# A change to a kernel

A Trainium2 kernel in Tile. Each change is traced through the code before it is run; then its result is given, and at the end why.

## The inputs

From the reference program:

~~~python
kernel_name = 'mk_gnn_resnorm_d1_gnn_r8_8e77fd'
~~~

The reference program's inputs, by name, type and shape:

~~~text
x: float32 [12500, 128]
src: int32 [412500]
dst: int32 [412500]
edge_attr_64: float32 [412500, 64]
L0_gnn_Wn: float32 [128, 128]
L0_gnn_bn: float32 [128]
L0_gnn_Wq: float32 [128, 128]
L0_gnn_bq: float32 [128]
L0_gnn_Wk: float32 [128, 128]
L0_gnn_bk: float32 [128]
L0_gnn_Wv: float32 [128, 128]
L0_gnn_bv: float32 [128]
L0_gnn_We: float32 [64, 128]
L0_gnn_be: float32 [128]
L0_gnn_A1: float32 [384, 128]
L0_gnn_b1: float32 [128]
L0_gnn_A2: float32 [128, 8]
L0_gnn_b2: float32 [8]
L0_gnn_gamma: float32 [128]
L0_gnn_beta: float32 [128]
~~~

## The kernel

This version passes the check below. Parts that the changes do not touch are left out, as marked.

~~~python
from contextlib import ExitStack
import numpy as np
import concourse.bass as bass
import concourse.tile as tile
from concourse import bass_isa, mybir
from concourse._compat import with_exitstack
from concourse.masks import make_identity
FP = mybir.dt.float32
BF = mybir.dt.bfloat16
I32 = mybir.dt.int32
U8 = mybir.dt.uint8
HF = mybir.dt.float16
AF = mybir.ActivationFunctionType
ALU = mybir.AluOpType
AX = mybir.AxisListType
PSUM = bass.MemoryType.PSUM
DRAM = bass.MemoryType.DRAM
P = 128
D = 128
DE = 64
H = 8
EPS = 1e-5
SLOPE = 0.2
NB = 7
GT = 8
CG = 4
BLKS = 6
MORE = 2
# ... lines 29 to 36 stand in the diff
WIDTH = 15
BLK = 3
HOLD = 7
LATE = 3
R = 4
WR = 260
CH = 104
class Plan:
    def __init__(self, n, e, nb, groups):
        self.n, self.e, self.nb, self.groups = n, e, nb, groups
        at = lambda c: groups * c // 403
        ends = [at(part[-1]) for part in PARTS]
        self.parts = list(zip([0] + ends[:-1], ends))
        def means(g0, g1):
            return [
                (min(e, g1 * GT * P) - g0 * GT * P) * max(0, -(-(n - b) // nb)) / n
                for b in range(nb)
            ]
        self.tiles = [
# ... lines 56 to 62 stand in the diff
        self.fill = [
            [min(most, -(-int(most * P - m + 4.5 * m**0.5) // P)) for m in means(*part)]
            for part in self.parts[:TABS]
        ]
        self.lo = [[(most - f) * P for f in fill] for fill in self.fill]
        self.gate = max(
            g for g in range(self.parts[0][1])
            if all(m + 4.5 * m**0.5 <= lo for m, lo in zip(means(0, g), self.lo[0]))
        )
        self.rounds = []
        for p, (g0, g1) in enumerate(self.parts):
            t0 = 0
            for g in map(at, PARTS[p][:-1]):
                t = int(min(m - 4.4 * m**0.5 for m in means(g0, g)) // P) - t0
                assert t > 0
                self.rounds.append((p, g, t0, t))
# ... lines 79 to 87 stand in the diff
            else:
                lo = first + np.array(self.lo[p] + [0]) if p < TABS else first
                out += [lo, first + full + np.array([0] * self.nb + [self.trash])]
        return np.array(out, np.float32)
def general(
    ctx, tc, n_edges, x, xT, src, dst, ea, WqT, WkT, WeT, Wv, Wn, A1, A2, bq, bk, be, bv, bn, b1,
    b2, gamma, beta, out,
):
    nc = tc.nc
    nb = x.shape[1]
    rows = P * nb
    T = src.shape[1]
    G = T // GT
    HALF = GT * P // 2
    const = ctx.enter_context(tc.tile_pool(name="gconst", bufs=1))
    dram = ctx.enter_context(tc.tile_pool(name="gdram", bufs=1, space=DRAM))
    tq = dram.tile([rows, D], FP, name="tq")
    tk = dram.tile([rows, D], FP, name="tk")
    tv = dram.tile([rows, D], FP, name="tv")
    acc = [dram.tile([rows + P, D], FP, name=f"acc{r}") for r in range(R)]
    srcI = const.tile([P, T], I32)
    nc.sync.dma_start(out=srcI, in_=src)
    nc.vector.tensor_scalar(srcI, srcI, rows - 1, None, op0=ALU.min)
    dstI = const.tile([P, T], I32)
    nc.sync.dma_start(out=dstI, in_=dst)
    ident = const.tile([P, P], FP)
    make_identity(nc, ident)
    below = const.tile([P, P], FP)
    nc.gpsimd.memset(below, 1.0)
    nc.gpsimd.affine_select(
        out=below, in_=below, compare_op=ALU.is_gt, fill=0.0, base=0,
        pattern=[[-1, P]], channel_multiplier=1,
    )
    spare = const.tile([P, 1], FP)
    nc.gpsimd.iota(spare, pattern=[[0, 1]], base=rows, channel_multiplier=1,
                   allow_small_or_imprecise_dtypes=True)
    eps = const.tile([P, 1], FP)
    nc.vector.memset(eps, EPS)
    def row_bcast(ap, n, name):
        t = const.tile([P, n], FP, name=name)
        nc.scalar.dma_start(out=t, in_=ap.to_broadcast([P, n]))
        return t
    b2_b = row_bcast(b2.rearrange("h o -> o h"), H, "b2_b")
    gamma_b = row_bcast(gamma, D, "gamma_b")
    beta_b = row_bcast(beta, D, "beta_b")
    A2s = const.tile([D, H], FP)
    nc.scalar.dma_start(out=A2s, in_=A2)
    We2 = const.tile([P, 2, D], FP)
    with tc.tile_pool(name="gprep", bufs=1) as prep, tc.tile_pool(
        name="gnodes", bufs=3
    ) as nodes, tc.tile_pool(name="gpprep", bufs=1, space=PSUM) as pprep, tc.tile_pool(
        name="gpnode", bufs=4, space=PSUM
    ) as pnode:
        zero = prep.tile([P, (nb + 1) * D], FP)
        nc.gpsimd.memset(zero, 0.0)
        for r in range(R):
            if r == 0:
                nc.scalar.dma_start(out=acc[0][rows:, :], in_=zero[:, :D])
            else:
                nc.scalar.dma_start(
                    out=acc[r].rearrange("(p b) d -> p (b d)", p=P), in_=zero
                )
        W, WeS, bias = first_layer(nc, prep, pprep, WqT, WkT, WeT, Wv, Wn, A1, bq, bk, be, bv, bn, b1)
        nc.vector.memset(We2, 0.0)
        nc.vector.tensor_copy(We2[0:DE, 0, :], WeS[0:DE, :])
        nc.vector.tensor_copy(We2[DE:P, 1, :], WeS[DE:P, :])
        Wf = W.rearrange("k s d -> k (s d)")
        for g in range(nb // NB):
            xt = nodes.tile([D, NB, P], FP)
            nc.sync.dma_start(out=xt, in_=xT[:, g * NB : (g + 1) * NB, :])
            ns = nodes.tile([P, 4, NB, D], FP)
            for j in range(NB):
                pn = pnode.tile([P, 4 * D], FP)
                nc.tensor.matmul(pn, xt[:, j, :], Wf, start=True, stop=True)
                nc.vector.tensor_add(
                    ns[:, :, j, :],
                    pn.rearrange("p (s d) -> p s d", s=4),
                    bias,
                )
            for s, t in enumerate((tq, tk, tv, acc[0][:rows, :])):
# ... lines 168 to 181 left out
    with tc.tile_pool(name="gea", bufs=3) as eap, tc.tile_pool(
        name="ggath", bufs=3
    ) as gp, tc.tile_pool(name="ghid", bufs=4) as hp, tc.tile_pool(
        name="gph", bufs=5, space=PSUM
    ) as php, tc.tile_pool(name="gpsc", bufs=2, space=PSUM) as pscp:
        for c0 in range(0, G, CG):
# ... lines 188 to 192 left out
            for gi in range(ng):
# ... lines 194 to 199 left out
                for h in range(2):
                    ph = php.tile([D, HALF], FP)
                    nc.tensor.matmul(ph, We2[:, h, :], eat[:, gi, :], start=True, stop=False)
                    for i in range(GT // 2):
                        for n, t in enumerate((qg, kg)):
# ... lines 205 to 208 left out
                    low = hp.tile([D, HALF], FP)
                    nc.scalar.activation(low, ph, AF.Copy, scale=SLOPE)
                    hm = hp.tile([D, HALF], FP)
                    nc.vector.tensor_tensor(hm, ph, low, op=ALU.max)
# ... lines 213 to 229 left out
    t0 = n_edges // P
# ... lines 231 to 248 left out
    with tc.tile_pool(name="gvg", bufs=3) as vp, tc.tile_pool(
        name="gsel", bufs=2 * GT + 2
    ) as sp, tc.tile_pool(name="gscr", bufs=2) as scrp, tc.tile_pool(
        name="gidx", bufs=3
    ) as ip, tc.tile_pool(name="gso", bufs=3) as op_, tc.tile_pool(
        name="gpT", bufs=4, space=PSUM
    ) as pTp, tc.tile_pool(name="gpo", bufs=4, space=PSUM) as pop:
# ... lines 256 to 290 left out
        def back(g, vg, sels, idx):
            so = op_.tile([P, GT, D], FP)
            for q in range(GT // 4):
                po = pop.tile([P, 4, D], FP)
# ... lines 295 to 312 left out
    with tc.tile_pool(name="gfin", bufs=2) as fp, tc.tile_pool(name="gst", bufs=4) as stp:
        for g in range(nb // NB):
# ... lines 315 to 318 left out
            for r in range(R):
                nc.sync.dma_start(
                    out=parts[:, r, :, :],
                    in_=acc[r][:rows, :].rearrange("(p b) d -> p b d", p=P)[:, bl, :],
# ... lines 323 to 329 left out
def first_layer(nc, prep, pprep, WqT, WkT, WeT, Wv, Wn, A1, bq, bk, be, bv, bn, b1):
# ... lines 331 to 339 left out
    for i, b in enumerate((bq, bk, be)):
# ... lines 341 to 410 left out
):
    nc = tc.nc
    nb = plan.nb
    T = src.shape[1]
    G = T // GT
    NBK = nb + 1
    EG = GT * P
    const = ctx.enter_context(tc.tile_pool(name="const", bufs=1))
# ... lines 419 to 423 left out
    atab = [dram.tile([P, nb, D], FP, name=f"atab{r}") for r in range(NR)]
    rtab = [dram.tile([plan.rows, WR], FP, name=f"rtab{k}") for k in range(TABS)]
# ... lines 426 to 443 left out
    for j, part in enumerate((1.0, -1.0)):
# ... lines 445 to 453 left out
    for j, part in enumerate((1.0, -1.0)):
# ... lines 455 to 473 left out
    fmax = max(plan.tiles[k] - plan.cap // P + max(plan.fill[k]) for k in range(TABS))
# ... lines 475 to 481 left out
    def fill(k, n):
        b, top = 0, plan.tiles[k]
        while b < nb:
# ... lines 485 to 487 left out
            a = plan.cap // P - plan.fill[k][b]
# ... lines 489 to 491 left out
    def fill_piece(k, b, m, a, f, source=None):
        cap = plan.cap
        piece = nc.sync.dma_start(
            out=rtab[k][b * cap : (b + m) * cap, :]
# ... lines 496 to 501 left out
        if k == 0 and source is None:
            tc.declare_no_dep(piece, group="rows0.0", reason="rows that no record has reached")
# ... lines 504 to 526 left out
    with tc.tile_pool(name="prep", bufs=1) as prep, tc.tile_pool(
        name="pprep", bufs=1, space=PSUM
    ) as pprep, tc.tile_pool(name="pnode", bufs=4, space=PSUM) as pnode:
# ... lines 530 to 552 left out
        for to, of in ((Wqh, W), (bias_qh, bias)):
            nc.vector.tensor_copy(to, of[:, 0:4:3, :])
    power = const.tile([P, nb], FP)
    bad = const.tile([P, 4 + 2 * NR], FP)
# ... lines 557 to 566 left out
    def edges(tmp, c, size):
# ... lines 568 to 575 left out
        first = tmp.tile([size, 1], FP, name="first")
        nc.vector.tensor_scalar(
            first[:m, :], dI[:m, 0:1], float(nb * P - SPAN - 1), 0.0,
# ... lines 579 to 581 left out
        nc.vector.tensor_scalar(db[:m, :], dI[:m, :], first[:m, :], None, op0=ALU.subtract)
        nc.sync.dma_start(out=dtab[g0:g1, :], in_=db[:m, :])
        dl = tmp.tile([size, EG], BF, name="dl")
        nc.vector.tensor_scalar(dl[:m, :], dI[:m, :], first[:m, :], None, op0=ALU.subtract)
        row = tmp.tile([size, 1], I32, name="row")
        nc.vector.tensor_scalar(row[:m, :], first[:m, :], 3.0, None, op0=ALU.mult)
# ... lines 588 to 590 left out
        yield
        nc.vector.tensor_reduce(mm[:m, 1, c : c + 1], dl[:m, :], AX.X, ALU.min)
        nc.sync.dma_start(out=start[:, g0:g1], in_=stab[g0:g1, :].rearrange("g o -> o g"))
        yield
        q = tmp.tile([P, size * GT], FP, name="q")
        qm, sm = q[:, : m * GT], sI[:, : m * GT]
        nc.vector.tensor_scalar(
            qm, sm, 1.0 / nb, 0.5 / nb - 0.5, op0=ALU.mult, op1=ALU.add
        )
        nc.vector.tensor_scalar(qm, qm, 1.5 * 2.0**23, None, op0=ALU.add)
        nc.vector.tensor_scalar(qm, qm, 1.5 * 2.0**23, None, op0=ALU.subtract)
        yield
        nc.vector.tensor_copy(srcl[:, ts], qm)
        pad = tmp.tile([P, size * GT], FP, name="pad")
        nc.vector.tensor_scalar(
            pad[:, : m * GT], sm, nb * P - 0.5, float(nb), op0=ALU.is_gt, op1=ALU.mult
        )
        yield
        nc.vector.scalar_tensor_tensor(qm, qm, -float(nb), sm, op0=ALU.mult, op1=ALU.add)
        bf = blk[:, ts]
        nc.vector.tensor_add(bf, qm, pad[:, : m * GT])
        bg = bf.rearrange("p (g t) -> p g t", t=GT)
        tw = tmp.tile([P, size * GT], BF, name="tw")
        nc.vector.memset(tw, 0.0)
        tg = tw[:, : m * GT].rearrange("p (g t) -> p g t", t=GT)
        for d in range(1, GT):
            if d % 2:
                yield
            same = tmp.tile([P, size, GT], BF, name="same")
            nc.vector.tensor_tensor(
                same[:, :m, d:], bg[:, :, d:], bg[:, :, : GT - d], op=ALU.is_equal
            )
            nc.vector.tensor_add(tg[:, :, d:], tg[:, :, d:], same[:, :m, d:])
        nc.vector.tensor_copy(twin[:, ts], tw[:, : m * GT])
    with tc.tile_pool(name="tmp", bufs=1) as tmp:
        for _ in edges(tmp, 0, CH):
            pass
    def spans():
        lim = const.tile([P, 2], FP)
        for i, (op, most) in enumerate(((ALU.max, SPAN - 1.0), (ALU.min, 0.0))):
            nc.vector.tensor_reduce(lim[:, i : i + 1], mm[:, i, :], AX.X, op)
            sign = 1.0 if op == ALU.max else -1.0
            nc.vector.tensor_scalar(
                bad[:, i : i + 1], lim[:, i : i + 1], sign, -sign * most, op0=ALU.mult, op1=ALU.add
            )
    node = const.tile([P, 1], FP)
    nc.vector.tensor_scalar(node, iotaP, 1.0 / 3, -1.0 / 3, op0=ALU.mult, op1=ALU.add)
    nc.vector.tensor_scalar(node, node, 1.5 * 2.0**23, None, op0=ALU.add)
    nc.vector.tensor_scalar(node, node, 1.5 * 2.0**23, None, op0=ALU.subtract)
    spare = const.tile([P, 1], FP)
    nc.vector.tensor_scalar(
        spare, node, SPAN - 0.5, -512.0, op0=ALU.is_gt, op1=ALU.mult
    )
    nc.vector.tensor_add(node, node, spare)
    above = const.tile([P, P], BF)
    nc.gpsimd.memset(above, 1.0)
    nc.gpsimd.affine_select(
        out=above, in_=above, compare_op=ALU.is_gt, fill=0.0, base=0,
        pattern=[[1, P]], channel_multiplier=-1,
    )
    rest = const.tile([P, P], BF)
    nc.vector.tensor_scalar(rest, above, -1.0, 1.0, op0=ALU.mult, op1=ALU.add)
    making = ctx.enter_context(ExitStack())
    def far(name, bufs, **k):
        return making.enter_context(tc.tile_pool(name=name, bufs=bufs, side="right", **k))
    one = far("one", 1)
    eap = far("ea", 3)
    dsp = far("dst", 2)
    wp = far("win", 2)
    kvp = far("kvs", 5)
    lp = far("plc", 2)
    ixp = far("idx", 6)
    rp = far("rec", 6)
    pkvp = far("pkv", 1, space=PSUM)
    pcp = far("pcn", 1, space=PSUM)
    late = {}
    qp = pool("qs", 3)
    slp = pool("sl", 7)
    rowp = pool("row", 2)
    op_ = pool("oht", 3)
# ... lines 671 to 677 stand in the diff
    pscp = pool("psc", 1, space=PSUM)
    psmp = pool("psm", 2, space=PSUM)
    pair = [None]
    data, ids, ohds, ohs, few, ats, idxs = {}, {}, {}, {}, {}, {}, {}
    firsts = []
    pcs = {}
    ready, made_rows = {}, [1]
    masks, placed, lims = {}, {}, {}
    last_rounds = [r for r, q in enumerate(plan.rounds) if q[1] == plan.parts[q[0]][1]]
    for t in sorted({plan.rounds[r][3] for r in last_rounds}):
        placed[t] = const.tile([P, t], FP, name=f"placed{t}")
        nc.gpsimd.iota(placed[t], pattern=[[1, t]], base=-t * P, channel_multiplier=t,
                       allow_small_or_imprecise_dtypes=True)
    def begin(p):
        pcs[p] = pcp.tile([P, 4 * P], FP, name="pc")[:, :NBK]
        nc.tensor.matmul(
            pcs[p], ident[0:NP, p : p + 1].to_broadcast([NP, P]), firsts[0], start=True,
            stop=False, skip_group_check=True,
        )
    def make(p):
        g0, g1 = plan.parts[p]
        mine = [r for r, q in enumerate(plan.rounds) if q[0] == p]
        gates = {plan.rounds[r][1]: r for r in mine}
        def load(g):
            if g >= G:
                return
            if g % 2 == 0:
                m = min(2, G - g)
                eat = eap.tile([P, 2, EG // 2], FP)
                nc.sync.dma_start(out=eat[:, :m, :], in_=ea[:, g : g + m, :])
                pair[0] = eat
            eat = pair[0][:, g % 2, :]
            ready[g] = made_rows[0]
            row = nc.values_load(
                start[0:1, g : g + 1], engines=[mybir.EngineType.SP],
                skip_runtime_bounds_check_because="starts are held within the table on the chip",
            )
            kvs = kvp.tile([P, 2 * D], BF)
            nc.sync.dma_start(
                out=kvs,
                in_=kvtab.rearrange("n (s w) -> (n s) w", s=3)[bass.ds(row, P), :],
            )
            data[g] = eat, kvs
        def load_ids(g):
            if g >= G or g % 2:
                return
            m = min(2, G - g)
            dstb = dsp.tile([P, 2, EG], U8)
            nc.sync.dma_start(
                out=dstb[:, :m, :].rearrange("p g e -> p (g e)"),
                in_=dtab[g : g + m, :].rearrange("g e -> (g e)")[None, :]
                .to_broadcast([P, m * EG]),
            )
            flat = dstb.rearrange("p g e -> p (g e)")
            ids[g] = flat[:, : EG + P if m > 1 else EG], 0
            ids[g + 1] = flat[:, EG - P : 2 * EG], 1
        def onehots(g):
            if g >= G:
                return
            oh = lp.tile([P, 2, NBK, 4], BF)
            nc.vector.tensor_tensor(
                oh,
                blk[:, g * GT : (g + 1) * GT]
                .rearrange("p (h o t) -> p h o t", h=2, o=1).to_broadcast([P, 2, NBK, 4]),
                iotaE[:, :NBK, :].rearrange("p (o b) t -> p o b t", o=1)
                .to_broadcast([P, 2, NBK, 4]),
                op=ALU.is_equal,
            )
            few[g] = lp.tile([P, NBK], BF, name="few")
            with nc.allow_low_precision("counts of up to eight"):
                nc.vector.tensor_reduce(
                    few[g], oh.rearrange("p h b t -> p b h t"), AX.XY, ALU.add
                )
            row, first = ids.pop(g)
            wide = wp.tile([P, 3, 3 * P + 2], BF, name="ohd")
            for r in (slice(0, 3),) if g + 1 < G or first else (slice(0, 2), slice(2, 3)):
                to = wide[:, r, : 3 * P]
                cols = slice(3 * P * r.start, min(3 * P * r.stop, row.shape[1]))
                if r.start:
                    to = to[:, :, : cols.stop - cols.start]
                nc.vector.tensor_scalar(to, row[:, cols], node, None, op0=ALU.is_equal)
            ohds[g] = [
                wide[:, t // 3, t % 3 * P : t % 3 * P + P] for t in range(first, first + GT)
            ]
            ohs[g] = oh
        def count(g, m):
            nc.tensor.matmul(
                pcs[p + (g >= g1)], m, few[g], start=False, stop=False, skip_group_check=True
            )
        def before(g):
            if g >= G:
                return
            if g == g1:
                ended(gates[g])
                begin(p + 1)
            elif g in gates:
                certain(gates[g])
            if p == 0 and g == plan.gate:
                gated()
            count(g, above)
        def masked(g):
            if g >= G:
                return
            ats[g] = one.tile([P, GT, NBK], FP, name="ats")
            nc.vector.tensor_tensor(
                ats[g].rearrange("p (h t) b -> p h t b", h=2),
                pcs[p + (g >= g1)].rearrange("p (o q b) -> p o q b", o=1, q=1)
                .to_broadcast([P, 2, 4, NBK]),
                ohs.pop(g).rearrange("p h b t -> p h t b"), op=ALU.mult,
            )
        def places(g):
            if g >= G:
                return
            pos = lp.tile([P, GT], FP)
            nc.vector.tensor_reduce(pos, ats.pop(g), AX.X, ALU.add)
            idx = ixp.tile([P, GT], I32)
            nc.vector.scalar_tensor_tensor(
                idx, pos, float(plan.rows - GT), twin[:, g * GT : (g + 1) * GT],
                op0=ALU.min, op1=ALU.add,
            )
            idxs[g] = idx
        def after(g):
            if g < G:
                count(g, rest)
                few.pop(g)
        def rows(g, j):
            (eat, kvs), ohd = data[g], ohds[g]
            pk = pkvp.tile([P, 2, 2, 2 * D], FP, name="pkv")
            for i in range(2):
                for h in range(2):
                    t = h * (GT // 2) + j + i
                    nc.tensor.matmul(
                        pk[:, i, h, :], ohd[t], kvs,
                        start=(h == 0), stop=False,
                    )
            for i in range(2):
                nc.tensor.matmul(
                    pk[:, i, :, :D], eat[:, (j + i) * P : (j + i + 1) * P], WeS,
                    start=False, stop=True,
                )
            return pk
        def evacuate(g, j, pk):
            rec = rp.tile([P, 2, 2, WR], FP)
            nc.scalar.activation(rec[:, :, :, : 2 * D], pk, AF.Copy)
            nc.scalar.activation(
                rec[:, :, :, 2 * D :],
                srcl[:, g * GT : (g + 1) * GT]
                .rearrange("p (h t o) -> p t h o", h=2, o=1)[:, j : j + 2, :, :]
                .to_broadcast([P, 2, 2, WR - 2 * D]),
                AF.Copy,
            )
            for h in range(2):
                for i in range(2):
                    t = h * (GT // 2) + j + i
                    nc.gpsimd.nop()
                    one_tile = nc.gpsimd.indirect_dma_start(
                        out=rtab[p % TABS][:, :],
                        out_offset=bass.IndirectOffsetOnAxis(ap=idxs[g][:, t : t + 1], axis=0),
                        in_=rec[:, i, h, :], in_offset=None,
                    ).ins
                    at = sum(plan.rounds[r][1] <= g for r in mine)
                    for k in range(at + 1):
                        tc.declare_no_dep(
                            one_tile, group=f"rows{p}.{k}", reason="rows of their own"
                        )
                    for k in range(at):
# ... lines 844 to 849 stand in the diff
        def limits(g):
            if p == 0 and g == plan.gate:
                names = {"low": NP + 2 * mine[-1]}
            elif g in gates:
                row = NP + 2 * gates[g]
                names = {"low": row, "high": row + 1} if g == g1 else {"low": row}
            else:
                return
            lims[p] = [one.tile([P, NBK], FP, name=name) for name in names]
            for lim, row in zip(lims[p], names.values()):
                nc.sync.dma_start(out=lim, in_=bounds[row : row + 1, :].to_broadcast([P, NBK]))
# ... lines 861 to 882 stand in the diff
                masks[r][:, : nb * t].rearrange("p (b t) -> p b t", t=t),
                placed[t].rearrange("p (o t) -> p o t", o=1).to_broadcast([P, nb, t]),
                over[:, :nb].rearrange("p (b o) -> p b o", o=1).to_broadcast([P, nb, t]),
                op=ALU.is_ge,
            )
        if p == 0:
            firsts.append(const.tile([NP, NBK], FP, name="firsts"))
            nc.sync.dma_start(out=firsts[0], in_=bounds[:NP, :])
            for g in range(4):
                load_ids(g)
                load(g)
            onehots(0)
            begin(0)
            before(0)
            masked(0)
            places(0)
        for g in range(g0, g1):
            yield
            load(g + 4)
            load_ids(g + 3)
            limits(g + 4)
            pk = rows(g, 0)
            after(g)
            onehots(g + 1)
            yield
            evacuate(g, 0, pk)
            yield
            before(g + 1)
            yield
            pk = rows(g, 2)
            masked(g + 1)
            yield
            evacuate(g, 2, pk)
            idxs.pop(g)
            places(g + 1)
            data.pop(g)
            ohds.pop(g)
            yield
        if p == NP - 1:
            ended(gates[g1])
    units = []
    for p, (*_, t) in enumerate(plan.rounds):
        wide = max(1, min(BLK, WIDTH // t))
        units += [
            (p, list(range(b, min(b + wide, nb))), t) for b in range(0, nb, wide)
        ]
    NU = len(units)
    ref = const.tile([P, NU + 1], FP)
    nc.vector.memset(ref, 3e38)
    sums = const.tile([P, NU], FP)
    nc.vector.memset(sums, 0.0)
    refs = const.tile([P, nb], FP)
    last = [NU]
    turns = [0]
    state = {}
    def spare_buffer(i):
        j = i - (NU - sum(p == NR - 1 for p, _, _ in units))
        return int(j >= 0 and j % (BLKS + MORE) % (BLKS // MORE + 1) == BLKS // MORE)
    def lags(p, nk):
        L, e = 2 * nk, 1
        turn = 11 if nk > 3 else 12
        if p == NR - 1:
            return last_lags(nk)
        f = L + 4 + 3 * e
        return dict(
            every=max(8, L), lead=turn + 8, sources=-turn - 2 - e, turn=-turn,
            turned=-turn + 1 + e, spread=-turn + 3 + 2 * e, q=-9, onehot=-1 - e, sloped=1,
            leaky=2, scores=L + 1, above=L + 2 + e, heads=L + 3 + 2 * e, maxima=f, maximum=f + 1,
            reference=f + 2 + e, weights=f + 3 + e, old=f - 1, lowered=f + 6 + e,
            select=f + 1 + e, weigh=f + 3 + e, add=f + 5 + e, total=f + 4 + e + L,
            store=f + 7 + e + L,
        )
    def last_lags(nk):
        L, e = 2 * nk, int(nk > 3)
        turn, f = 12 + e, L + 6 + e
        return dict(
            every=max(6, L), lead=22 + 3 * e, sources=-turn - 3, turn=-turn, turned=-turn + 2,
            spread=-turn + 5, q=-9, onehot=-2, sloped=1, leaky=2, scores=L + 1, above=L + 3,
            heads=L + 5, maxima=f, maximum=f + 1, reference=f + 2 + e, weights=f + 3 + e,
            old=f - 1, lowered=f + 6 + e, select=f + 1 + e, weigh=f + 3 + e, add=f + 5 + e,
            total=f + 4 + e + L, store=f + 7 + e + L,
        )
    def sums_of(bp):
        plans, s0, first, free, done, starts, ends = [], 19, None, ([], []), [], {}, {}
# ... lines 967 to 973 stand in the diff
            held = MORE if mine is free[1] else BLKS
            load_at = mine[-held] + 1 if len(mine) >= held else 0
            lead = o["lead"] if p in starts or p == 0 else o["lead"] + LATE
            s0 = max(s0, load_at + lead - 1)
            if first is not None:
                s0 = max(s0, first - o["maxima"])
            if len(done) > 1:
                s0 = max(s0, done[-2] + 1 - o["heads"])
            load_at = max(load_at, s0 - lead)
            mine.append(s0 + o["total"] - 1)
            done.append(s0 + o["total"])
            first = s0 + o["maxima"] + 2 * nk
            starts.setdefault(p, load_at)
            ends[p] = load_at
            plans.append((nt, nk, s0, load_at, o))
        steps = {}
        def do(step, fn, *args, late=0):
            steps.setdefault(max(int(step // 1), 0), []).append((late + step % 1, fn, args))
        def load(i):
# ... lines 993 to 998 stand in the diff
                in_=rtab[p % TABS][bs[0] * cap : (bs[0] + m) * cap, :]
                .rearrange("(u c) w -> u c w", u=m)[:, t0 * P : (t0 + t) * P, :]
                .rearrange("u (p t) w -> p u (t w)", p=P),
            ).ins
# ... lines 1003 to 1008 stand in the diff
            bs = units[i][1]
            qs = qp.tile([P, BLK, 2, D], HF, name="qs")
            nc.sync.dma_start(
                out=qs[:, : len(bs), :, :].rearrange("p b s d -> p b (s d)"),
                in_=qtab[:, bs[0] : bs[-1] + 1, :],
            )
            state[i]["qs"] = qs
        def sources(i):
            st, nt = state[i], plans[i][0]
            st["sl"] = slp.tile([P, TM], BF, name="sl")
            p, bs, t = units[i]
            if p not in masks:
                nc.vector.tensor_copy(st["sl"][:, :nt], st["rt"][:, :nt, 2 * D])
                return
            nc.vector.scalar_tensor_tensor(
                st["sl"][:, :nt], masks[p][:, bs[0] * t : (bs[-1] + 1) * t], -1e30,
                st["rt"][:, :nt, 2 * D], op0=ALU.mult, op1=ALU.add,
            )
        def turn(i):
            st, nt = state[i], plans[i][0]
            st["pT"] = late.get("turn", pscp).tile([P, 4 * P], FP, name="psc")
            nc.tensor.matmul(
                st["pT"][:nt, :P], st["sl"][:, :nt], identB, start=True, stop=True
            )
        def turned(i):
            st, nt = state[i], plans[i][0]
            st["slT"] = scp.tile([TM, P], U8, name="slT")
            nc.scalar.activation(st["slT"][:nt, :], st.pop("pT")[:nt, :P], AF.Relu)
        def put(i):
            st, nt = state[i], plans[i][0]
            st["row"] = srow.tile([TM, P], U8, name="row")
            nc.scalar.dma_start(out=st["row"][:nt, :], in_=st.pop("slT")[:nt, :])
        def spread(i):
            st, nt = state[i], plans[i][0]
            st["rowB"] = late.get("row", rowp).tile([P, TM * P], U8, name="rowB")
            nc.sync.dma_start(
                out=st["rowB"][:, : nt * P],
                in_=st.pop("row")[:nt, :].rearrange("t e -> (t e)")[None, :]
                .to_broadcast([P, nt * P]),
            )
        def onehot(i, t0, n, k):
            st = state[i]
            st["oh"][k] = op_.tile([P, 4 * P], BF, name="ohT")
            _, bs, t = units[i]
            for u in range(t0 // t, (t0 + n - 1) // t + 1):
                a, b = max(t0, u * t), min(t0 + n, (u + 1) * t)
                nc.vector.tensor_scalar(
                    st["oh"][k][:, (a - t0) * P : (b - t0) * P], st["rowB"][:, a * P : b * P],
                    iotaP, power[:, bs[u] : bs[u] + 1], op0=ALU.is_equal, op1=ALU.mult,
                )
        def hidden(i, t0, c, n, k):
            st = state[i]
            oh = st["oh"].pop(k)
            turns[0] += 1
            ph = (late["ph"] if late and turns[0] % 4 > 1 else php).tile(
                [D, 4 * P], FP, name="ph"
            )
            for j in range(n):
                nc.tensor.matmul(
                    ph[:, j * P : (j + 1) * P], st["rt"][:, t0 + j, :D], ident,
                    is_transpose=True, start=(j == 0), stop=False,
                )
            t, j0 = units[i][2], t0
            while j0 < t0 + n:
                j1 = min(t0 + n, (j0 // t + 1) * t)
                cols = slice((j0 - t0) * P, (j1 - t0) * P)
                for s in range(2):
                    nc.tensor.matmul(
                        ph[:, cols], st["qs"][:, j0 // t, s, :], oh[:, cols], start=False,
                        stop=(s == 1 and j1 == t0 + n),
                    )
                j0 = j1
            st["hm"][k] = hp.tile([D, 4 * P], FP, name="hm")
            st["ph", k] = ph
        def sloped(i, t0, c, n, k):
            hm = state[i]["hm"][k][:, : n * P]
            nc.scalar.activation(hm, state[i]["ph", k][:, : n * P], AF.Copy, scale=SLOPE)
        def leaky(i, t0, c, n, k):
            hm, ph = state[i]["hm"][k][:, : n * P], state[i].pop(("ph", k))
            nc.vector.tensor_tensor(hm, ph[:, : n * P], hm, op=ALU.max)
        def slices(m):
            return min(4, m), [(j, min(4, m - j)) for j in range(0, m, 4)]
        def scores(i, t0, m):
            st = state[i]
            sw, sl = slices(m)
            psc = pscp.tile([P, 4 * P], FP, name="psc")
            for q, (j, n) in enumerate(sl):
                nc.tensor.matmul(
                    psc[32 * q : 32 * q + 32, : n * P], A2s, st["hm"].pop(q)[:, : n * P],
# ... lines 1098 to 1100 left out
            st["z"] = psc, [(0, 32 * full, sw)] + [
                (32 * q, 32 * q + 32, n) for q, (_, n) in enumerate(sl) if q >= full
# ... lines 1103 to 1111 left out
        def heads(i, t0, m):
# ... lines 1113 to 1116 left out
            z = st.pop("z")
# ... lines 1118 to 1133 left out
        def maximum(i):
            st = state[i]
            psS = st["psS"]
            nc.tensor.matmul(
                psS[:, :P], st.pop("mx").to_broadcast([P, P]), ident, start=True, stop=True
# ... lines 1139 to 1149 left out
        def weights(i):
            st, nt, u = state[i], plans[i][0], i
            st["w"] = scp.tile([P, TM], FP, name="w")
            nc.scalar.activation(
                st["w"][:, :nt], st.pop("S")[:, :nt], AF.Exp, bias=ref[:, u : u + 1],
# ... lines 1155 to 1166 left out
        def weigh(i, t0, n):
            st = state[i]
            ohs = st["sel"].pop(t0)
# ... lines 1170 to 1185 left out
                state[i]["by"] = scp.tile([P, BLK], FP, name="by")
# ... lines 1187 to 1190 left out
        def add(i, t0, n):
            st, t = state[i], units[i][2]
            ohw = st["sel"].pop(t0)
# ... lines 1194 to 1199 left out
        def total(i):
            st, (p, bs, _) = state[i], units[i]
            m, psS = len(bs), st.pop("psS")
# ... lines 1203 to 1208 left out
            old, by = st["old"], st.pop("by")
# ... lines 1210 to 1214 left out
        def store(i):
            p, bs, _ = units[i]
            nc.sync.dma_start(
                out=atab[p][:, bs[0] : bs[-1] + 1, :], in_=state.pop(i)["old"][:, : len(bs), :]
            )
        def pieces(i):
            at = list(range(0, plans[i][0], 4)) + [plans[i][0]]
            return list(zip(at[:-1], at[1:]))
        for i, (nt, nk, s0, load_at, o) in enumerate(plans):
# ... lines 1224 to 1230 left out
            for k, (c, c1) in enumerate(pieces(i)):
# ... lines 1232 to 1237 left out
            do(s0 + o["above"], above_zero, i)
# ... lines 1239 to 1245 left out
            for j, t0 in enumerate(range(0, nt, 4)):
# ... lines 1247 to 1252 left out
        tail = plans[NU - sum(p == NR - 1 for p, _, _ in units)][3]
        closing(bp, do, tail, s0 + o["weights"], s0 + o["store"])
        order = lambda at: [(fn, args) for _, fn, args in sorted(at, key=lambda x: x[0])]
        return [order(steps.get(s, [])) for s in range(max(steps) + 1)], [
            max(starts[p] - HOLD, ends[p - 1] + 1) if p else 0 for p in range(NR)
        ]
    def closing(bp, do, s0, s1, s2):
# ... lines 1260 to 1272 left out
        def put_x(g):
            t = gb.pop(("x", g)).rearrange("p a b w -> p (a b w)")
# ... lines 1275 to 1326 left out
        def fetch(st):
            bl = st["bl"]
            rt = bp.tile([P, TM, WR], FP, name="rt").rearrange("p t w -> p (t w)")
            for k, (name, of) in enumerate((("hs", htab), ("part", atab[NR - 1]), ("xs", xtab))):
# ... lines 1331 to 1371 left out
        def stats(st, k):
# ... lines 1373 to 1380 left out
            for n, name in enumerate(("sum", "dif", "rstd", "off")):
# ... lines 1382 to 1409 left out
        def at(s, t, fn, *args):
            if 0 <= t < ng:
                do(s, fn, groups[t], *args)
        first = s1 + 8
        for t in range(-2, ng + 3):
            s = first + t
            at(s, t + 2, fetch)
            at(s, t + 1, diagonals)
            at(s, t - 1, gained)
            at(s, t + 1, joined)
            at(s, t - 1, added)
            at(s, t, stats, 1)
            at(s, t - 3, scales, 2)
            at(s, t - 3, normed, "o", 2)
            at(s, t, spread, 1)
            at(s, t, root, 1)
            at(s, t - 2, stats, 2)
            at(s, t, scales, 1)
            at(s, t - 2, spread, 2)
            at(s, t, normed, "n1", 1)
            at(s, t - 2, root, 2)
            at(s, t - 3, leave)
# ... lines 1432 to 1434 left out
        for name, bufs in (("xq", 2), ("nq", 1), ("eq", 1))
    )
    empties(np_)
    def powers(g, q):
        most = power[:, g * NB : (g + 1) * NB]
        less = np_.tile([P, NB], FP, name="least")
        nc.vector.tensor_reduce(most, q, AX.X, ALU.max)
        nc.vector.tensor_reduce(less, q, AX.X, ALU.min)
        yield
        nc.vector.scalar_tensor_tensor(
            most, less, -1.0, most, op0=ALU.mult, op1=ALU.max
        )
        nc.vector.tensor_scalar(most, most, 2.0**-70, None, op0=ALU.max)
        bits = most.bitcast(I32)
# ... lines 1449 to 1453 left out
        nc.vector.tensor_scalar(most, most, 2.0**-14, None, op0=ALU.mult)
# ... lines 1455 to 1459 left out
    def parts3(to, rest, half):
        most = len(to) - 1
        for s in range(most + 1):
            nc.scalar.activation(to[s], rest, AF.Copy)
            yield
            if s < most:
# ... lines 1466 to 1470 left out
    def tables():
# ... lines 1472 to 1482 left out
        for i, (kv, g) in enumerate(jobs):
            load_x(i + 1)
            xt = xts.pop(i)
# ... lines 1486 to 1522 left out
    def covered():
        most = np_.tile([1, G], FP, name="most")
        g = 0
        while g < G:
# ... lines 1527 to 1529 left out
            nc.vector.memset(most[:, g:h], float(3 * NB * P * ready.get(g, ng) - P))
            g = h
        nc.vector.tensor_tensor(most, start, most, op=ALU.subtract)
        nc.vector.tensor_reduce(bad[0:1, 2 + 2 * NR : 3 + 2 * NR], most, AX.X, ALU.max)
    begun, free_at = [], 0
    for p, (_, g, _, t) in enumerate(plan.rounds):
# ... lines 1536 to 1538 left out
    with tc.manual_schedule():
# ... lines 1540 to 1544 left out
        ):
            pieces = list(fill(k, 2))
            fills += [
                (i0 + (i1 - i0) * j // len(pieces), (k, *piece, source))
                for j, piece in enumerate(pieces)
# ... lines 1550 to 1554 left out
        for i, _ in enumerate(_ for p in range(NP) for _ in make(p)):
            while fills and fills[-1][0] <= i:
                fill_piece(*fills.pop()[1])
# ... lines 1558 to 1574 left out
            while r + 1 < NR and i >= 6 * begun[r + 1]:
                r += 1
            if r + 1 < NR:
# ... lines 1578 to 1589 left out
        for name, of, bufs, k in (
            ("blk", "blk2", MORE, {}), ("end", "end", 4, {}), ("gamma", "gam", 1, {}),
            ("row", "row2", ROWS, {}), ("ph", "ph2", 2, dict(space=PSUM)),
            ("turn", "trn", 1, dict(space=PSUM)),
        ):
# ... lines 1595 to 1598 left out
def kernel_body(tc, n, n_edges, x, xT, src, dst, dst_g, bounds, xN, *rest):
    nc = tc.nc
    plan = Plan(n, n_edges, x.shape[1], src.shape[1] // GT)
    with tc.tile_pool(name="flag", bufs=1) as fpool:
# ... lines 1603 to 1605 left out
        other = nc.values_load(flag[0:1, 0:1], min_val=0, max_val=1)
        with tc.If(other > 0):
            with ExitStack() as ctx:
                general(ctx, tc, n_edges, x, xT, src, dst, *rest)
def kernel(**inputs):
    import concourse.bacc as bacc
    from concourse.bass_utils import run_bass_kernel_spmd as run
    a = {k.replace("L0_gnn_", ""): np.asarray(v) for k, v in inputs.items()}
    n, d = a["x"].shape
    e = a["src"].shape[0]
    nb = -(-n // (P * NB)) * NB
# ... lines 1617 to 1619 left out
    def padded(v, rows, fill=0):
        o = np.full((rows, *v.shape[1:]), fill, v.dtype)
# ... lines 1622 to 1648 left out
    for name, v in ins.items():
        v = np.ascontiguousarray(v)
# ... lines 1651 to 1659 left out
    r = run(nc, [arrays], core_ids=[0])
    return r.results[0]["out_0"].reshape(P * nb, d)[:n]
~~~

## The check

Each version is built for the chip and then run in the instruction-level simulator with its race detector on. The run must end, and the outputs must be finite and agree with the reference within bounds. A version can fail by a data race, a semaphore race, a deadlock, NaN or inf, wrong values, a read of memory that it has not written, or a refusal by the build. The simulator fills memory that was never written with NaN and refuses most reads of bytes that still belong to an earlier tile. Tile gives a tile its slot at its first write; tiles of one tag take their slots in the order in which the code first writes them, while other ready work may be reordered; a deadlock over slots is found when the kernel is built.

## Change 1, to the kernel above

~~~diff
--- before.py
+++ after.py
@@ -29,8 +29,9 @@
 ROWS = 3
 XA = 3
 SPAN = 42
-PARTS = (74, 127, 166, 200), (260, 300, 330), (377, 403)
+PARTS = (74, 113, 142), (189, 227), (274, 301, 323), (363,), (403,)
 NP = len(PARTS)
+ABOVE = (0, 0, 0, 0, 9)
 NR = sum(map(len, PARTS))
 PACE = 11.2
 TABS = 2
@@ -56,7 +57,9 @@
             max(-(-int(np.ceil(m + 4.4 * m**0.5)) // P) for m in means(*part))
             for part in self.parts
         ]
-        most = max(self.tiles)
+        most = max(t + above for t, above in zip(self.tiles, ABOVE))
+        for p, above in enumerate(ABOVE):
+            assert not above or above >= self.tiles[p - TABS] + ABOVE[p - TABS]
         self.cap = most * P
         self.trash = GT * P
         self.rows = nb * self.cap + self.trash
@@ -79,9 +82,11 @@
                 t0 += t
             self.rounds.append((p, g1, t0, self.tiles[p] - t0))
     def bounds(self):
-        first = np.arange(self.nb + 1) * self.cap
-        out = [first] * NP
+        at = np.arange(self.nb + 1)
+        starts = [at * self.cap + P * t * (at < self.nb) for t in ABOVE]
+        out = starts[:]
         for p, g, t0, t in self.rounds:
+            first = starts[p]
             full = np.array([(t0 + t) * P] * self.nb + [0])
             if g < self.parts[p][1]:
                 out += [first + full, first + self.cap]
@@ -671,7 +676,7 @@
     zp_ = pool("z", 1)
     scp = pool("sc", 3)
     oldp = pool("old", 3)
-    maskp = pool("mask", 1)
+    maskp = pool("mask", 2)
     selp = pool("sel", 2)
     srow = pool("srow", 3, space=DRAM)
     php = pool("ph", 2, space=PSUM)
@@ -844,6 +849,11 @@
                         tc.declare_no_dep(
                             one_tile, group=f"loads{p}.{k}", reason="tiles that are full"
                         )
+                    if ABOVE[p]:
+                        for k in range(len(PARTS[p - TABS])):
+                            tc.declare_no_dep(
+                                one_tile, group=f"loads{p - TABS}.{k}", reason="other tiles"
+                            )
                     tc.add_to_no_dep_group(f"rows{p}.{at}", one_tile)
                     if p == 0 and g < plan.gate:
                         tc.declare_no_dep(one_tile, group="fill0", reason="not up to there yet")
@@ -861,22 +871,17 @@
         def worst(a, b, to, c):
             nc.vector.tensor_tensor(to, a, b, op=ALU.subtract)
             nc.vector.tensor_reduce(bad[:, c : c + 1], to, AX.X, ALU.max)
-        def counted():
-            runf = one.tile([P, NBK], FP, name="run")
-            nc.vector.tensor_copy(runf, pcs[p])
-            return runf
         def gated():
-            runf = counted()
-            worst(runf, lims.pop(p)[0], runf, 3 + 2 * NR)
+            low = lims.pop(p)[0]
+            worst(pcs[p], low, low, 3 + 2 * NR)
         def certain(r):
-            runf = counted()
-            worst(lims.pop(p)[0], runf, runf, 2 + 2 * r)
+            low = lims.pop(p)[0]
+            worst(low, pcs[p], low, 2 + 2 * r)
         def ended(r):
-            runf = counted()
-            pcs.pop(p)
+            run = pcs.pop(p)
             low, over = lims.pop(p)
-            worst(low, runf, low, 2 + 2 * r)
-            worst(runf, over, over, 3 + 2 * r)
+            worst(low, run, low, 2 + 2 * r)
+            worst(run, over, over, 3 + 2 * r)
             t = plan.rounds[r][3]
             masks[r] = maskp.tile([P, nb * max(placed)], BF, name="mask")
             nc.vector.tensor_tensor(
@@ -967,7 +972,7 @@
         for p, bs, t in units:
             nt = len(bs) * t
             nk = -(-nt // 4)
-            o = lags(p, nk)
+            o = lags(p, max(nk, 3))
             if plans:
                 s0 += plans[-1][4]["every"]
             mine = free[spare_buffer(len(plans))]
@@ -993,6 +998,7 @@
             r, bs, t = units[i]
             cap, n, m = plan.cap, plans[i][0], len(bs)
             p, _, t0, _ = plan.rounds[r]
+            t0 += ABOVE[p]
             rt = (late["blk"] if spare_buffer(i) else bp).tile([P, TM, WR], FP, name="rt")
             rows_in = nc.sync.dma_start(
                 out=rt[:, :n, :].rearrange("p (u t) w -> p u (t w)", u=m),
@@ -1003,6 +1009,9 @@
             of_part = [k for k, q in enumerate(plan.rounds) if q[0] == p]
             for k in range(of_part.index(r) + 1, len(of_part)):
                 tc.declare_no_dep(rows_in, group=f"rows{p}.{k}", reason="tiles that are full")
+            if p + TABS < NP and ABOVE[p + TABS]:
+                for k in range(len(PARTS[p + TABS])):
+                    tc.declare_no_dep(rows_in, group=f"rows{p + TABS}.{k}", reason="other tiles")
             tc.add_to_no_dep_group(f"loads{p}.{of_part.index(r)}", rows_in)
             state[i] = dict(rt=rt, hm={}, oh={}, sel={})
         def load_q(i):
~~~

### Trace

**Step 1. The diff, hunk by hunk.**
- `PARTS` goes from three parts and nine rounds to five parts (0-142, 142-227, 227-323, 323-363, 363-403) and ten rounds. `ABOVE` is new.
- `most`/`cap`: row capacity per block in `rtab`, plus an assert.
- `bounds`: part starts shift by `P*ABOVE[p]`.
- `maskp`: SBUF pool, 1 to 2 buffers.
- `evacuate`: part 4's scatters are declared independent of part 2's loads.
- `counted()` removed: tag "run" in `one` goes, and VectorE reads PSUM tile "pc" directly.
- `lags(p, max(nk, 3))`: step offsets only.
- `load`: `t0 += ABOVE[p]`, and part 2's loads are declared independent of `rows4.*`.

**Step 2. Does the plan build?** A size near n=12000, e=412000 gives 403 groups and nb=98, and is used below as a working case. The largest blocks hold a fraction 123/12000 = 0.01025.
- Part 0: 145408 edges, m=1490, +4.4·38.6 = 1660, under 1664, so 13 tiles.
- Part 1: m=892, 1024 just reached, 8 tiles.
- Part 2: m=1008, 1147, 9 tiles.
- Part 3: m=420, 510, 4 tiles. Part 4: m=413, 4 tiles.

The assert for p=4 asks 9 >= tiles[2]+ABOVE[2] = 9, which holds. `most = max(13, 8, 9, 4, 9+4) = 13`. Every count lands just under a tile edge, which supports the assumed size.

**Step 3. Rounds.** Part 0: 648/128 gives 5 tiles at 74; 1025/128 gives 8 at 113, so t=3; last t=5. Part 1: 3, 5. Part 2: 3, 2, 4. Part 3: 4. Part 4: 4. `assert t > 0` holds for each intermediate round. Single-round parts skip the inner loop over `PARTS[p][:-1]` and get t0=0. `placed` has keys 4 and 5, and the mask tile is 98·5·2 = 980 bytes.

**Step 4. Do the bounds rows still index right?** `out` has NP=5 starts and then two per round, 25 rows. `limits` reads `NP + 2*gates[g]`, at most 23, and the high row 24. `firsts` is [5, NBK], and `ident[0:NP, p:p+1]` selects row p. `bad` has 4+2·10 = 24 columns; the last used is 3+20 = 23. `out = starts[:]` is a copy, so appends do not alter `starts`. The trash entry is unshifted through `(at < self.nb)`, so it stays at nb·cap. Indices agree.

**Step 5. Can the gate overwrite a pending limit?** `lo[0]` = 10·128 = 1280 (fill = ceil(348/128) = 3). The gate needs m+4.5√m <= 1280, m about 1129, so g=107. `limits(107)` runs in iteration 103 and `gated` pops it in iteration 106. `limits(113)` runs in iteration 109. A gate of 110 to 112 would collide in `lims[0]`; 107 or 108 does not. Other gates are at least 22 apart.

**Step 6. Part 4's addresses.** A block's records start at b·1664+9·128 and run at most 512 rows to the block's end at 1664. The load uses t0=9, t=4, so `(t0 + t) * P` = 1664 = cap and no slice leaves its block. Part 2 reads tiles 0-2, 3-4 and 5-8. The regions are disjoint, apart from the trash rows, which no load reads. An overflow from part 2 is caught by its high limit in `bad`, as the last-round check shows.

**Step 7. Are the stale rows initialised?** Part 4 reads tiles 9-12. Part 0 writes up to at least row 1280, and its fill covers tiles 10-12 up to `plan.tiles[0]` = 13. Part 2 reads 0-8, all inside the certain region. Part 1 fills tiles 5-7, and part 3 reads 0-3. For unwritten positions the mask is `placed >= over`, with over = run-(first+full). Since `first` carries the shift on both the count and the limit, the comparison is still position against count. Bytes are finite and masked.

**Step 8. Are the dropped dependencies too wide?** Part 4's scatters lose edges only to `loads2.0..2`. Edges to `loads0.*`, which read tiles 9-12, remain, as do those to `rows0.*` and `rows2.*`. The mirrored declaration covers p=2 with k in range(1), that is `rows4.0`. `p + TABS < NP` guards p=3 and 4. For p=0 and p=1, `ABOVE[2]` and `ABOVE[3]` are 0, so nothing is dropped. No conflicting pair is left unordered.

**Step 9. Must earlier loads be emitted before their table is reused?** Table 0 is rewritten from group 227. Round 2 has 33 units at 8 steps, 264 steps, about 24 groups if `PACE` means steps per group, so it finishes near 166. Part 1's last round starts at 227 and ends near 251, before 323. The lines that compute `begun` and `free_at` are left out, so this is only consistent with them.

**Step 10. Direct PSUM reads.** `worst(low, pcs[p], low, ...)` has one PSUM input and one SBUF input with SBUF output, legal on VectorE: the Trainium skill (PSUM) allows at most one PSUM tensor input. Both are [P, NBK] fp32. A synchronised read in the middle of a group is allowed there too. In `ended`, both reads of `run` are traced before `begin(p + 1)` first writes the next "pc" in its single slot, so release waits for them. The last `count(g, rest)` of the old part was issued earlier in the same iteration, in `after(g)`. Later count matmuls wait on VectorE by the tile's tracked accesses. In-place output at the same addresses is elementwise. `low` is overwritten and not used again; `over` still holds run-high for the mask.

**Step 11. Mask slots.** Masks are written at 142, 227, 323, 363 and 403. The third needs round 2 finished, the fourth round 4, the fifth round 7. Rounds 5, 6 and 7 start near 274, 301 and 325, so round 7 likely ends before 403. Two buffers give room at 363.

**Step 12. Lags and space.** Only round 6 (nt=6, nk=2) changes: L=6 instead of 4, `every` stays 8. Stages move later for fewer pieces, so producers stay ahead, and `free` and `done` are computed from the same `o`. The last round has t=4, nt=12, nk=3, unchanged by max. Masks grow by under 1 KiB, "run" goes away, and `fmax` falls from 4 to 3. The full SBUF sum cannot be formed.

**Step 13. Weighing.** No printed line leads to a fault. The riskiest new access is part 4 scattering into table 0 without waiting for part 2's loads; `starts` together with `t0 += ABOVE[p]` and the assert close it. Residual risk lies in the unprinted scheduling of fills and rounds, where a slot deadlock or misplaced emission could hide. The forecast is a pass.

Verdict before the run: it passes the check (chance of passing: 77 in 100).

### Result

The version passed the check. It also gave the right result on a Trainium2 chip.

## Why change 1 passed

A near version deadlocked:

~~~text
DeadlockException: Deadlock detected!
Tile psc_21279 (needed by I-21280, InstMatmult from kernel.py::1039) is waiting for a slot of tag 'psc' (without tag= or offset=, a tile's tag is its name) of pool 'psc' (bufs=1); all of that tag's slots are held by psc_21276.
Tile eat_21347 (needed by I-21348, InstDMACopy from kernel.py::712) is waiting for a slot of tag 'eat' (without tag= or offset=, a tile's tag is its name) of pool 'ea' (bufs=3); all of that tag's slots are held by eat_20417, eat_20769, eat_21068.
If the tiles on a line above must be live at the same time, raise bufs= for their tag or give some of them another tag.
  line 1667, in kernel: with tile.TileContext(nc) as tc:
~~~

From that version to this one:

~~~diff
--- before.py
+++ after.py
@@ -973,5 +973,5 @@
             nt = len(bs) * t
             nk = -(-nt // 4)
-            o = lags(p, nk)
+            o = lags(p, max(nk, 3))
             if plans:
                 s0 += plans[-1][4]["every"]
~~~

The easiest place to break is the shared single buffer `pscp = pool("psc", 1, space=PSUM)`: `turn` and `scores` both take tag `psc`. The new `PARTS` gives, in the working case, a two-tile round of 6-tile units (`nk` 2) and a 4-tile tail (`nk` 1).

With unclamped lags the unit two later turns at s0+16-12 = s0+4 if its `nk` is at most 3, and at s0+16-11 = s0+5 if its `nk` is 4. For `nk` 1, `scores` is at s0+3 and `above_zero`, the last reader of its `psc` tile, at s0+5, so the turn at s0+4 asks for the slot while that tile holds it. For `nk` 2 and a unit two later of `nk` at most 3, `scores` at s0+5 falls between `turn` (s0+4) and `turned` (s0+6). That overlap alone need not deadlock: at the same assumed size the kernel before the change has `nk` 2 tails in its three- and four-tile rounds, and it passes. With a unit two later of `nk` at most 3, `lags(p, max(nk, 3))` gives turn 4, turned 6, scores 7, and `above_zero` 9, which is step 1 of the next 8-step period, before its turn at 4.

The near version lacks only that clamp. Its message has a matmul needing `psc_21279` while `psc_21276` holds the slot. Counting lines through the diff, `kernel.py::1039` is the matmul in `turn`; the holder is likely a `scores` tile, though the message does not name it. The `eat` line is likely the same standstill seen from the loads. The rule comes from the code and the message.

The trace in hindsight. Steps 6 to 8 correctly close the risk of part 4 over part 2, but the line guarding against the deadlock was missed. Step 12 is false at "Only round 6 (nt=6, nk=2) changes: L=6 instead of 4": with the trace's 98 blocks, the two-block tails of three- and four-tile rounds also have `nk` 2, and round 6's own tail has 4 tiles, `nk` 1, L 2 to 6. Its "unchanged by max" is false too: the last round's tail has 8 tiles, so L goes 4 to 6. "so producers stay ahead" never tests the one `psc` slot. Steps 2, 3, 5, 7 and 11 rest on a guessed size; step 9 rests on left-out lines. The result settles the doubts about fills, order and space for this input.

To carry over. When new partitions create shorter units in a hand-timed pipeline, recompute each stage's step for the smallest unit, its tail included, and where a stage asks for a one-buffer tag while another stage holds it, check that the stage that frees it does not wait for work queued behind the request.
